# A change to a kernel

A Trainium2 kernel in raw Bass. Each change is traced through the code before it is run; then its result is given, and at the end why.

## The inputs

The reference program's inputs, by name, type and shape:

~~~text
x: float32 [16, 64, 256]
ctx_2048: float32 [16, 64, 256]
g_xattn: float32 [1]
g_ffn: float32 [1]
L0_xattn_ln_w: float32 [256]
L0_xattn_ln_b: float32 [256]
L0_xattn_wq: float32 [2048, 256]
L0_xattn_wq_scale: float32 []
L0_xattn_q_in_scale: float32 [256]
L0_xattn_wqx: float32 [2048, 256]
L0_xattn_wqx_scale: float32 []
L0_xattn_qx_in_scale: float32 [256]
L0_xattn_wk: float32 [1024, 256]
L0_xattn_wk_scale: float32 []
L0_xattn_k_in_scale: float32 [256]
L0_xattn_wv: float32 [1024, 256]
L0_xattn_wv_scale: float32 []
L0_xattn_v_in_scale: float32 [256]
L0_xattn_w_kv_x: float32 [2048, 256]
L0_xattn_qln_w: float32 [128]
L0_xattn_qln_b: float32 [128]
L0_xattn_kln_w: float32 [128]
L0_xattn_kln_b: float32 [128]
L0_xattn_qxln_w: float32 [128]
L0_xattn_qxln_b: float32 [128]
L0_xattn_kxln_w: float32 [128]
L0_xattn_kxln_b: float32 [128]
L0_xattn_wproj: float32 [256, 4096]
L0_xattn_proj_w_scale: float32 []
L0_xattn_proj_in_scale: float32 []
L0_xattn_proj_smooth: float32 [4096]
L0_ffn_router_w: float32 [16, 256]
L0_ffn_router_bias: float32 [16]
L0_ffn_Wu: float32 [16, 256, 128]
L0_ffn_Wg: float32 [16, 256, 128]
L0_ffn_Wd: float32 [16, 128, 256]
L0_ffn_Su: float32 [1, 256, 256]
L0_ffn_Sg: float32 [1, 256, 256]
L0_ffn_Sd: float32 [1, 256, 256]
~~~

## The kernel

This version passes the check below. Parts that the changes do not touch are left out, as marked.

~~~python
from contextlib import ExitStack
import numpy as np
import concourse.bass as bass
from concourse import mybir
F32 = mybir.dt.float32
F16 = mybir.dt.float16
BF16 = mybir.dt.bfloat16
U16 = mybir.dt.uint16
U32 = mybir.dt.uint32
ALU = mybir.AluOpType
ACT = mybir.ActivationFunctionType
AX = mybir.AxisListType
P = 128
NB, S, H = 16, 64, 256
TOK = NB * S
NT = TOK // P
HC = H // P
D = 128
NH, G = 16, 8
NE, TOPK, FE = 16, 2, 128
NSH = 2
NX = NE + NSH
EPS = 1e-5
FP8_MAX = 448.0
SCORE_SCALE = 1.0 / float(np.sqrt(D))
WKV_SCALE = 64.0
WF_SCALE = 16.0
NROW = 3 * NE + 1
COL = {}
# ... lines 30 to 34 left out
    COL[_name] = (_n, _n + _w)
    _n += _w
NCOL = _n
BANKS = [("k", 0), ("q", 0), ("q", 1), ("v", 0),
         ("k", 1), ("q", 2), ("q", 3), ("v", 1),
# ... lines 40 to 45 stand in the diff
    eng.wait_ge(sem, value)
def live(n, back):
    return not isinstance(n, int) or 0 <= n - back < 4 * NT
def run_steps(eng, step, between={}):
# ... lines 50 to 53 left out
            step(t, c)
# ... lines 55 to 61 stand in the diff
            return ctx.enter_context(nc.sbuf_tensor(name, shape, dt))
        def bank(name):
            return ctx.enter_context(nc.psum_tensor(name, [P, 512], F32))
        def sem(name):
            return ctx.enter_context(nc.semaphore(name))
        NU = 4
        NHT = NT // 2
        XW = 4 * HC * P
        proj_ps = [bank("proj_ps0"), bank("proj_ps1")]
        headT_ps = bank("headT_ps")
        probT_ps = bank("probT_ps")
        score_ps = bank("score_ps")
        pv_ps = [bank("pv_ps0"), bank("pv_ps1")]
        out_ps = bank("out_ps")
        wide_ps = [score_ps, out_ps, pv_ps[0], pv_ps[1]]
        xs = sb("xs", [P, NT * H], F32)
# ... lines 78 to 91 stand in the diff
        xn = rot[:, 0:4, :].rearrange("p a b -> p (a b)")
        xT = sb("xT", [P, HC, TOK], F32)
        xin = sb("xin", [P, XW], BF16)
        xpr = sb("xpr", [P, XW], F32)
# ... lines 96 to 102 stand in the diff
        reg1 = sb("reg1", [P, 2048], F32)
        reg2 = sb("reg2", [P, 2048], F32)
        prob = [reg1[:, 512 * i:512 * i + 512] for i in range(2)]
        probn = [reg1[:, 1024 + 512 * i:1536 + 512 * i] for i in range(2)]
        ctx_st = reg2[:, :]
# ... lines 108 to 115 stand in the diff
        ys = sb("ys", [P, 1024], F16)
        mx = sb("mx", [P, 8], F32)
        sm = sb("sm", [P, 8], F32)
# ... lines 119 to 136 stand in the diff
        tmv = sb("tmv", [P, NT, 2], F32)
        tw = sb("tw", [P, 8, NT], F32)
# ... lines 139 to 148 left out
        ht = [wkv_stage[:, 1024 + 512 * i:1536 + 512 * i] for i in range(2)]
        hf = [XHf[:, 4096 + 1024 * i:5120 + 1024 * i].bitcast(F32) for i in range(2)]
# ... lines 151 to 157 stand in the diff
        rws = tail[:, 1728:1760].rearrange("p (c e) -> p c e", c=HC)
        NTE = NT * NE
        ctxhf, ctxlf = [a[:, :, :].rearrange("p c t -> p (c t)").bitcast(F32) for a in (ctxh, ctxl)]
        rt = [ctxhf[:, NTE * i:NTE * (i + 1)].rearrange("p (t e) -> p t e", t=NT) for i in range(8)]
        m8 = ctxlf[:, 0:64].rearrange("p (t k) -> p t k", t=NT)
        i8 = ctxlf[:, 64:128].bitcast(U32).rearrange("p (t k) -> p t k", t=NT)
# ... lines 164 to 169 stand in the diff
        ld_x = [sem("ld_x0"), sem("ld_x1")]
        ld_cols = sem("ld_cols")
# ... lines 172 to 177 stand in the diff
        prep_done = sem("prep_done")
# ... lines 179 to 187 left out
        xclip_done = sem("xclip_done")
        xabs_done = sem("xabs_done")
# ... lines 190 to 202 stand in the diff
        achain = sem("achain")
        var_done = sem("var_done")
        log_done = sem("log_done")
        root_done = sem("root_done")
        nchain = sem("nchain")
# ... lines 208 to 214 stand in the diff
        score_done = sem("score_done")
# ... lines 216 to 220 left out
        probn_done = sem("probn_done")
        prob_hi = sem("prob_hi")
# ... lines 223 to 231 stand in the diff
        abs_done = sem("abs_done")
# ... lines 233 to 266 left out
        def _(sp):
# ... lines 268 to 271 left out
            sp.wait_ge(ld_w["k"], 16)
# ... lines 273 to 280 stand in the diff
                ge(sp, we_hi, n - 1)
                sp.dma_start(wst[par], wffn[bass.ds(e, 1), :, :].rearrange("a p n -> p (a n)")
                             if not isinstance(e, int) else wffn[e, :, :]).then_inc(we_ld[par], 16)
# ... lines 284 to 291 left out
            for t in range(NT):
                sp.wait_ge(y_ready, t + 1)
                sp.dma_start(out[t * P:(t + 1) * P, :], yo[t]).then_inc(stored, 16)
# ... lines 295 to 324 stand in the diff
                                 ctxh[:, :, :].rearrange("p c t -> p (c t)"), ALU.subtract)\
                  .then_inc(ctx_ready, 1)
            gp.wait_ge(prep_done, 1)
            def chained(sem, ins, count):
                ins.then_inc(sem, 1)
                gp.wait_ge(sem, count)
# ... lines 331 to 403 stand in the diff
                gp.dma_start(rws, rwT.rearrange("(c p) e -> p c e", p=P)).then_inc(ld_tail, 16)
            run_steps(gp, step, {NU * NT: load_tail})
            def low(n, j):
                gp.wait_ge(hid_hi, n + 1)
                ge(gp, down_done, n - 3)
                gp.tensor_tensor(hl[j % 4], hf[j % 2], hh[j % 4], ALU.subtract).then_inc(hid_lo, 1)
# ... lines 410 to 414 left out
        @block.scalar
# ... lines 416 to 421 stand in the diff
            act.activation(th[:, :], colv[:, a:a + 2], ACT.Tanh).then_inc(tanh_done, 1)
            act.preload_act_table_set("natural_log_exp_and_others")
            def root(n, src, mid, dst):
                act.wait_ge(ln_in, n + 1)
# ... lines 426 to 459 stand in the diff
                act.wait_ge(log_done, n + 1)
                act.activation(r0[:, :], vl[:, :], ACT.Exp, scale=-0.5).then_inc(root_done, 1)
            def norm_bank0(n, c):
# ... lines 463 to 474 stand in the diff
                    dst = kT[:, c % 2, :, :]
                act.activation(dst, headT_ps[:, :].rearrange("p (h t) -> p h t", h=4), ACT.Identity,
                               scale=col(kind + "w"), bias=col(kind + "b")).then_inc(headT_evac, 1)
            def expo(w, s):
# ... lines 479 to 491 stand in the diff
                if proj:
# ... lines 493 to 497 left out
                if proj:
                    evacuate(n, c, 1)
# ... lines 500 to 521 stand in the diff
                act.activation(zh[:, c, dst], z_ps[half][c][:, :], ACT.Copy)
                act.activation(zT[:, c, dst], z_ps[half][c][:, :], ACT.Copy).then_inc(z_evac, 1)
# ... lines 524 to 530 left out
            def split_hi(n, j):
                act.wait_ge(we_ld[j % 2], 16 * (n // 2 + 1) if isinstance(n, int) else 8 * (n - j % 2) + 16)
# ... lines 533 to 560 left out
            for j in range(4):
# ... lines 562 to 568 stand in the diff
                for j in range(NHT):
                    t = NHT * half + j
                    mm = pe.transpose(wide_ps[k][:, j * P:(j + 1) * P],
                                      xn[:, t * H + c * P:t * H + c * P + P], idf[:, :])
                mm.then_inc(xT_done, 1)
# ... lines 574 to 604 stand in the diff
            def head_transposes(n, c, i):
                pe.wait_ge((norm0_done, norm1_done, norm2_done)[i], n + 1)
                ge(pe, headT_evac, 3 * n + i)
                for h in range(4):
                    if i > 0:
                        dst = headT_ps[:, :].rearrange("p (g b h s) -> p g b h s", g=2, b=2, h=2)\
# ... lines 611 to 614 left out
                mm.then_inc(headT_done, 1)
            def scores(w, s):
                pe.wait_ge(headT_evac, 3 * w + 3)
                ge(pe, sub_done, w)
                for g in range(4):
                    for b in range(2):
                        mm = pe.matmul(score_ps[:, (2 * g + b) * S:(2 * g + b + 1) * S], qT[:, s, 2 * g + b, :],
# ... lines 622 to 636 stand in the diff
                    for b in range(2):
# ... lines 638 to 644 left out
                mm.then_inc(pv_done, 1)
            def output(w, u, tile):
# ... lines 647 to 649 left out
                for h in range(8):
                    mm = pe.matmul(out_ps[:, 0:H], catq[u % 2][:, h * P:(h + 1) * P], wp[:, 8 * u + h, :],
                                   start=(u == 0 and h == 0), stop=(u == NU - 1 and h == 7))
                mm.then_inc(op_done, 1)
# ... lines 654 to 660 stand in the diff
                    pe.wait_ge(z_evac, HC * half + c)
                for j in range(NHT):
                    mm = pe.transpose(z_ps[half][c][:, j * P:(j + 1) * P],
                                      xn2[half][:, j * H + c * P:j * H + c * P + P], idf[:, :])
                mm.then_inc(z_done, 1)
            def router(half):
                pe.wait_ge(z_evac, HC * (half + 1))
# ... lines 668 to 675 left out
            def step(t, c):
# ... lines 677 to 698 left out
                if heads:
                    head_transposes(n - 1, before, 1)
# ... lines 701 to 710 stand in the diff
                for j in range(NHT):
                    mm = pe.transpose(cps[0:NROW, j * P:(j + 1) * P], cbt[:, NHT * half + j, 0:NROW], idb)
                mm.then_inc(combT_done, 1)
# ... lines 714 to 782 left out
        def _(ve):
            links = [0]
            def link(ins):
                links[0] += 1
                ins.then_inc(dchain, 1)
                ve.wait_ge(dchain, links[0])
# ... lines 789 to 803 left out
            a0, b0 = COL["in_k"][0], COL["in_qx"][1]
            ve.reciprocal(sinv[:, :], colv[:, a0:b0])
            a0, b0 = COL["smooth"]
            ve.reciprocal(smi[:, :], colv[:, a0:b0])
# ... lines 808 to 820 stand in the diff
            link(ve.tensor_scalar(gate[:, 2:3], gate[:, 0:1], col("s_pin"), None, ALU.mult))
            row_stats(0, NT, ld_x)
            var, mean = tmv[:, :, 1], tmv[:, :, 0]
            ve.tensor_scalar(tw[:, 0, :], var, EPS, None, ALU.add).then_inc(ln_in, 1)
# ... lines 825 to 829 left out
            ve.tensor_scalar(tw[:, 0, :], tw[:, 5, :], EPS, None, ALU.add).then_inc(ln_in, 1)
# ... lines 831 to 834 left out
            for t in range(NT):
                ins = ve.tensor_scalar(xn[:, t * H:(t + 1) * H], xs[:, t * H:(t + 1) * H],
# ... lines 837 to 844 stand in the diff
                ve.wait_ge(clip, n + 1)
                ve.tensor_scalar(ya[:, :].bitcast(U16), y.bitcast(U16), 0x7FFF, None,
                                 ALU.bitwise_and).then_inc(absolute, 1)
                ve.wait_ge(absolute, n + 1)
                ve.tensor_scalar(ym[:, :], ya[:, :], 128.0, 3.0, ALU.mult, ALU.max).then_inc(mag, 1)
                ve.wait_ge(mag, n + 1)
                ve.tensor_tensor(ys[:, :], y, ym[:, :], ALU.add).then_inc(big, 1)
                ve.wait_ge(big, n + 1)
                if wait_free:
                    wait_free()
# ... lines 855 to 887 stand in the diff
                ve.tensor_reduce(mx[:, :], s3, AX.X, ALU.max).then_inc(max_done, 1)
                ve.wait_ge(max_done, w + 1)
                ge(ve, probn_done, w - 1)
                ve.tensor_tensor(prob[s].rearrange("p (g t) -> p g t", t=S), s3,
                                 mx[:, :].unsqueeze(2).to_broadcast([P, 8, S]),
                                 ALU.subtract).then_inc(sub_done, 1)
            def softmax_sum(w, s):
                ve.wait_ge(exp_done, w + 1)
                ve.tensor_reduce(sm[:, :], prob[s].rearrange("p (g t) -> p g t", t=S), AX.X,
                                 ALU.add).then_inc(sum_done, 1)
                ve.wait_ge(sum_done, w + 1)
                ve.reciprocal(rinv[:, s, :], sm[:, :]).then_inc(rinv_done, 1)
            def over_smooth(w, u):
# ... lines 901 to 907 left out
                ins.then_inc(y_done, 1)
# ... lines 909 to 912 left out
            def residual(t):
                ve.wait_ge(op_done, NU * (t + 1))
                xt = xs[:, bass.ds(t * H, H)]
                ve.scalar_tensor_tensor(xt, out_ps[:, 0:H], gate[:, 2:3], xt, ALU.mult, ALU.add)\
                  .then_inc(res_done, 1)
# ... lines 918 to 928 stand in the diff
                if proj:
                    stats(n, c, 0)
                    stats(n, c, 1)
# ... lines 932 to 937 stand in the diff
                    residual(t - 1)
# ... lines 939 to 949 stand in the diff
                row_stats(r.start, r.stop)
                ve.tensor_scalar(tw[:, 0, r], var[:, r], EPS, None, ALU.add).then_inc(ln_in, 1)
            def rows_scale(half):
                r = slice(NHT * half, NHT * half + NHT)
                ve.wait_ge(ln_root, 3 + half)
# ... lines 955 to 962 stand in the diff
                                           tw[:, 2, t:t + 1], tn[:, 1, t:t + 1], ALU.mult, ALU.add)
                ins.then_inc(xn_done, 1)
            def z_low(half, c):
                sl = slice(half * 512, half * 512 + 512)
                ve.wait_ge(z_evac, HC * half + c + 1)
                ve.tensor_tensor(zl[:, c, sl], zT[:, c, sl], zh[:, c, sl], ALU.subtract).then_inc(zl_done, 1)
# ... lines 969 to 1076 left out
def kernel(**inputs):
# ... lines 1078 to 1080 left out
    at = {k[len("L0_xattn_"):]: a for k, a in v.items() if k.startswith("L0_xattn_")}
# ... lines 1082 to 1087 stand in the diff
        [per_row(at[k]) for k in ("ln_w", "ln_b", "k_in_scale", "q_in_scale", "v_in_scale", "qx_in_scale",
# ... lines 1089 to 1092 left out
    rowc = np.concatenate([np.broadcast_to(ff["router_bias"][None, :], (P, NE)),
                           np.broadcast_to(np.arange(NE, dtype=np.float32)[None, :], (P, NE))], axis=1)
    sel = np.zeros((NROW, NX, P), np.float32)
# ... lines 1096 to 1101 left out
    wffn = np.concatenate([up(ff["Wu"], ff["Su"]), up(ff["Wg"], ff["Sg"]),
# ... lines 1103 to 1111 stand in the diff
    for name, a in arrays.items():
        a = np.ascontiguousarray(a)
        feed["in_" + name] = a
        args.append(nc.dram_tensor("in_" + name, a.shape, mybir.dt.from_np(a.dtype), kind="ExternalInput").ap())
    args.append(nc.dram_tensor("out_y", (TOK, H), F32, kind="ExternalOutput").ap())
# ... lines 1117 to 1119 left out
~~~

## The check

Each version is built for the chip and then run in the instruction-level simulator with its race detector on. The run must end, and the outputs must be finite and agree with the reference within bounds. A version can fail by a data race, a semaphore race, a deadlock, NaN or inf, wrong values, a read of memory that it has not written, or a refusal by the build. The simulator fills memory that was never written with NaN and refuses most reads of bytes that still belong to an earlier tile. The race detector takes semaphore waits and drains, with what follows from them, as order. Queue order serves between TensorE's matmuls and transposes, except in the row-tile case below; on another engine it does not order a compute instruction's write after an earlier compute instruction's read, whatever the distance. It also counts as data races, when nothing orders them, two engines on one PSUM bank and 32-partition quadrant, reads included; two matmuls from different row tiles of one tiling mode into one bank and quadrant; and two Pool instructions in which different Q7 cores both read or both write the same 16 partitions, the cores being counted from each operand's start partition. A wait on an engine's compute instruction covers its earlier compute instructions. Most reads of SBUF or PSUM bytes last written under another tensor's name are refused, padding included.

## Change 1, to the kernel above

~~~diff
--- before.py
+++ after.py
@@ -40,6 +40,12 @@
          ("kx", 0), ("qx", 0), ("qx", 1), ("vx", 0),
          ("kx", 1), ("qx", 2), ("qx", 3), ("vx", 1)]
 XORDER = ("k", "q", "v", "qx")
+FOLDS = [(kind, b, c) for group in (BANKS[0:4], BANKS[4:8], BANKS[8:12], BANKS[12:16])
+         for kind, b in group for c in range(2)]
+NFOLD = len(FOLDS) // 4
+ON_PE = [0]
+for _kind, _b, _c in FOLDS:
+    ON_PE.append(ON_PE[-1] + (_kind != "vx"))
 def ge(eng, sem, value):
     if isinstance(value, int) and value <= 0:
         return
@@ -55,7 +61,7 @@
     for n in range(4 * (NT - 1), 4 * NT + 4):
         between.get(n, lambda: None)()
         step(n // 4, n % 4)
-def build(nc, x, cols, rowc, ident, sel, ctxT, wkvT, wqT, wkT, wvT, wqxT, wpT, rwT, wffn, out):
+def build(nc, x, cols, rowc, ident, cen, sel, ctxT, wkvN, wqN, wkN, wvN, wqxN, wpT, rwT, wffn, out):
     ctx = ExitStack()
     with ctx:
         def sb(name, shape, dt):
@@ -78,14 +84,23 @@
         colv = sb("colv", [P, NCOL], F32)
         rowv = sb("rowv", [P, 2 * NE], F32)
         idf = sb("idf", [P, P], F32)
-        XHf = sb("XH", [P, NT * XW], F16)
-        XLf = sb("XL", [P, NT * XW], F16)
+        cenf = sb("cenf", [P, P], F32)
+        cenb = sb("cenb", [P, P], BF16)
+        idb0 = sb("idb0", [P, P], BF16)
+        arena = sb("arena", [P, 32768], F16)
+        xq = arena[:, 0:NT * XW]
+        NW = {"k": G * D, "q": NH * D, "v": G * D, "qx": NH * D}
+        whi, wlo, o = {}, {}, NT * XW
+        for part in (whi, wlo):
+            for kind in XORDER:
+                part[kind] = arena[:, o:o + HC * NW[kind]].rearrange("p (c o) -> p c o", c=HC)
+                o += HC * NW[kind]
         ctxh = sb("ctxh", [P, HC, TOK], F16)
         ctxl = sb("ctxl", [P, HC, TOK], F16)
         wkvh = sb("wkvh", [P, HC, 2 * G * D], F16)
         wkvl = sb("wkvl", [P, HC, 2 * G * D], F16)
-        wb = {"q": sb("wq_sb", [P, HC, NH * D], BF16), "k": sb("wk_sb", [P, HC, G * D], BF16),
-              "v": sb("wv_sb", [P, HC, G * D], BF16), "qx": sb("wqx_sb", [P, HC, NH * D], BF16)}
+        XHf = arena[:, 0:8192]
+        XLf = arena[:, 8192:16384]
         wp = sb("wp_sb", [P, 2 * NH, H], BF16)
         rot = sb("rot", [P, 6, 512], F32)
         raw = [[rot[:, 3 * i + b, :] for b in range(3)] for i in range(2)]
@@ -96,7 +111,6 @@
         xn2 = [xpr[:, :], rot[:, 3:5, :].rearrange("p a b -> p (a b)")]
         qT = sb("qT", [P, 2, 8, P], F32)
         kT = sb("kT", [P, 2, 4, P], F32)
-        vf = sb("vf", [P, 2, 512], F32)
         vh = sb("vh", [P, NU, 512], F16)
         vl16 = sb("vl16", [P, NU, 512], F16)
         wkv_stage = sb("wkv_stage", [P, 4096], F32)
@@ -108,8 +122,13 @@
         probT = [reg2[:, 512 * i:512 * i + 512].bitcast(F16) for i in range(2)]
         catq = [reg2[:, 1024 + 512 * i:1536 + 512 * i].bitcast(BF16) for i in range(2)]
         wkv_st = wkv_stage[:, :]
-        probs = sb("probs", [P, 2, 1024], F16)
-        idh = sb("idh", [P, P], F16)
+        wpf = wp[:, :, :].rearrange("p h o -> p (h o)")
+        wraw = {"q": wpf[:, 0:4096], "qx": wpf[:, 4096:8192],
+                "k": kT[:, :, :, :].rearrange("p a h t -> p (a h t)").bitcast(BF16),
+                "v": qT[:, 0, :, :].rearrange("p h t -> p (h t)").bitcast(BF16)}
+        wraw = {k: a.rearrange("p (h i) -> p h i", i=H) for k, a in wraw.items()}
+        wraw["kx"] = wkv_stage[:, 0:2048].rearrange("p (h i) -> p h i", i=H)
+        vx_st = wkv_stage[:, 2048:4096].rearrange("p (c o) -> p c o", c=HC)
         yv = sb("yv", [P, 1024], BF16)
         ya = sb("ya", [P, 1024], BF16)
         ym = sb("ym", [P, 1024], F16)
@@ -119,18 +138,18 @@
         rinv = sb("rinv", [P, 2, 8], F32)
         NLH = 12
         st = sb("st", [P, NLH, 6], F32)
-        mean2 = sb("mean2", [P, NLH], F32)
-        vw = sb("vw", [P, 6, NLH], F32)
+        vw = sb("vw", [P, 3, NLH], F32)
         va = sb("va", [P, NLH], F32)
         vl = sb("vl", [P, NLH], F32)
         r0 = sb("r0", [P, NLH], F32)
-        nw = sb("nw", [P, 5, NLH], F32)
+        nw = sb("nw", [P, 2, NLH], F32)
         cw = sb("cw", [P, NLH], F32)
-        cb = sb("cb", [P, NLH], F32)
         sinv = sb("sinv", [P, 4 * HC], F32)
         smi = sb("smi", [P, 2 * NH], F32)
-        lnC = sb("lnC", [P, 6, 2, NLH], F32)
+        epsc = sb("epsc", [P, 2, NLH], F32)
         lnW = sb("lnW", [P, 2, NLH], F32)
+        lnI = sb("lnI", [P, 2, NLH], F32)
+        newt = sb("newt", [P, 2, NLH], F32)
         th = sb("th", [P, 2], F32)
         gate = sb("gate", [P, 3], F32)
         tst = sb("tst", [P, NT, 6], F32)
@@ -151,7 +170,7 @@
         hh = [XHf[:, 6144 + 512 * i:6656 + 512 * i] for i in range(NS)]
         hl = [reg1[:, 256 * i:256 * i + 256].bitcast(F16) for i in range(NS)]
         yo = [wkv_stage[:, 2048 + 256 * i:2304 + 256 * i] for i in range(NT)]
-        tail = wb["qx"][:, :, :].rearrange("p c o -> p (c o)").bitcast(F32)
+        tail = arena[:, 16384:20480].bitcast(F32)
         sel_sb = tail[0:NROW, 0:NX * P // 2].bitcast(BF16).rearrange("p (e m) -> p e m", e=NX)
         combT = tail[0:NROW, 1152:1664].bitcast(BF16)
         idb = tail[:, 1664:1728].bitcast(BF16)
@@ -164,6 +183,16 @@
         i8f = ctxlf[:, 128:192].rearrange("p (t k) -> p t k", t=NT)
         rs8 = ctxlf[:, 192:216].rearrange("p (a t) -> p a t", a=3)
         cbt = ctxlf[:, 256:256 + NT * 32].bitcast(BF16).rearrange("p (t e) -> p t e", t=NT)
+        def fold_bank(j):
+            return (headT_ps, probT_ps, pv_ps[0], pv_ps[1])[j % 2 + (2 if j >= NFOLD else 0)]
+        def fold_source(j):
+            kind, b, c = FOLDS[j]
+            o = slice(512 * b, 512 * b + 512)
+            if kind == "vx":
+                return vx_st[:, c, o], WKV_SCALE, [w[:, c, G * D + 512 * b:G * D + 512 * b + 512] for w in (wkvh, wkvl)]
+            if kind == "kx":
+                return fold_bank(j)[:, :], WKV_SCALE, [w[:, c, o] for w in (wkvh, wkvl)]
+            return fold_bank(j)[:, :], col("in_" + kind, c), [w[kind][:, c, o] for w in (whi, wlo)]
         def col(name, c=0):
             a = COL[name][0] + c
             return colv[:, a:a + 1]
@@ -172,6 +201,10 @@
         ld_small = sem("ld_small")
         ld_ctx = sem("ld_ctx")
         ld_wkv = sem("ld_wkv")
+        cen_done = sem("cen_done")
+        fold_done = sem("fold_done")
+        fold_hi = sem("fold_hi")
+        fold_lo = sem("fold_lo")
         ld_w = {k: sem("ld_w" + k) for k in ("k", "q", "v", "qx")}
         ld_wp = sem("ld_wp")
         ld_tail = sem("ld_tail")
@@ -190,13 +223,8 @@
         xmag_done = sem("xmag_done")
         xbig_done = sem("xbig_done")
         xgrid_done = sem("xgrid_done")
-        xpr_done = sem("xpr_done")
-        xhi_done = sem("xhi_done")
-        xs_ready = sem("xs_ready")
         ctx_hi = sem("ctx_hi")
         ctx_ready = sem("ctx_ready")
-        wkv_hi = sem("wkv_hi")
-        wkv_ready = sem("wkv_ready")
         proj_done = sem("proj_done")
         proj_evac = sem("proj_evac")
         bn_done = sem("bn_done")
@@ -208,7 +236,6 @@
         coef_done = sem("coef_done")
         norm0_done = sem("norm0_done")
         norm1_done = sem("norm1_done")
-        scale2_done = sem("scale2_done")
         norm2_done = sem("norm2_done")
         headT_done = sem("headT_done")
         headT_evac = sem("headT_evac")
@@ -223,9 +250,7 @@
         prob_lo = sem("prob_lo")
         v_hi = sem("v_hi")
         v_lo = sem("v_lo")
-        idh_done = sem("idh_done")
         probT_done = sem("probT_done")
-        probT_evac = sem("probT_evac")
         pv_done = sem("pv_done")
         y_done = sem("y_done")
         clip_done = sem("clip_done")
@@ -273,8 +298,7 @@
             sp.dma_start(ctx_st.rearrange("p (c t) -> p c t", c=HC),
                          ctxT.rearrange("(c p) t -> p c t", p=P)).then_inc(ld_ctx, 16)
             sp.wait_ge(ld_w["q"], 16)
-            sp.dma_start(wkv_st.rearrange("p (c t) -> p c t", c=HC),
-                         wkvT.rearrange("(c p) t -> p c t", p=P)).then_inc(ld_wkv, 16)
+            sp.dma_start(wkv_st, wkvN).then_inc(ld_wkv, 16)
             sp.wait_ge(proj_done, 4 * NU * NT)
             def load(e, n, par):
                 ge(sp, we_lo, n - 1)
@@ -295,30 +319,18 @@
             sp.wait_ge(stored, 16 * NT)
         @block.gpsimd
         def _(gp):
-            for k, w in (("k", wkT), ("q", wqT), ("v", wvT), ("qx", wqxT)):
-                gp.dma_start(wb[k][:, :, :], w.rearrange("(c p) o -> p c o", p=P)).then_inc(ld_w[k], 16)
-            gp.dma_start(wp[:, :, :], wpT.rearrange("(h p) o -> p h o", p=P)).then_inc(ld_wp, 16)
-            def tile_of(buf, T):
-                return buf[:, bass.ds(T * XW, XW)]
+            for k, w in (("k", wkN), ("q", wqN), ("v", wvN), ("qx", wqxN)):
+                gp.dma_start(wraw[k].rearrange("p h i -> p (h i)"), w).then_inc(ld_w[k], 16)
+            def load_output_weights():
+                gp.wait_ge(fold_done, ON_PE[4 * NFOLD])
+                gp.dma_start(wp[:, :, :], wpT.rearrange("(h p) o -> p h o", p=P)).then_inc(ld_wp, 16)
             def inputs_over_scale(T):
                 gp.wait_ge(xT_evac, 4)
-                ge(gp, xpr_done, T)
+                ge(gp, xgrid_done, T)
                 gp.tensor_tensor(xin[:, :].rearrange("p (j c t) -> p j c t", j=4, c=HC),
                                  xT[:, :, bass.ds(T * P, P)].unsqueeze(1).to_broadcast([P, 4, HC, P]),
                                  sinv[:, :].rearrange("p (j c) -> p j c", j=4).unsqueeze(3)
                                  .to_broadcast([P, 4, HC, P]), ALU.mult).then_inc(xin_done, 1)
-            def inputs_times_scale(T):
-                gp.wait_ge(xgrid_done, T + 1)
-                ge(gp, xs_ready, T)
-                a0 = COL["in_k"][0]
-                gp.tensor_tensor(xpr[:, :].rearrange("p (n t) -> p n t", t=P),
-                                 xin[:, :].rearrange("p (n t) -> p n t", t=P),
-                                 colv[:, a0:a0 + 4 * HC].unsqueeze(2).to_broadcast([P, 4 * HC, P]),
-                                 ALU.mult).then_inc(xpr_done, 1)
-            def inputs_low(T):
-                gp.wait_ge(xhi_done, T + 1)
-                gp.tensor_tensor(tile_of(XLf, T), xpr[:, :], tile_of(XHf, T),
-                                 ALU.subtract).then_inc(xs_ready, 1)
             def context_low():
                 gp.wait_ge(ctx_hi, 1)
                 gp.tensor_tensor(ctxl[:, :, :].rearrange("p c t -> p (c t)"), ctx_st,
@@ -331,73 +343,50 @@
             def variance(n, x):
                 gp.wait_ge(bn_done, n + 1)
                 ge(gp, coef_done, n)
-                even, odd = st[:, :, 1], st[:, :, 4]
-                gp.tensor_tensor(mean2[:, :], even, odd, ALU.add)
                 gp.tensor_tensor(vw[:, 0, :], st[:, :, 2], st[:, :, 5], ALU.add)
-                chained(achain, gp.tensor_tensor(vw[:, 1, :], even, odd, ALU.subtract), 4 * n + 1)
-                gp.tensor_tensor(vw[:, 3, :], vw[:, 0, :], lnC[:, 0, x, :], ALU.mult)
-                chained(achain, gp.tensor_tensor(vw[:, 2, :], vw[:, 1, :], vw[:, 1, :], ALU.mult), 4 * n + 2)
-                chained(achain, gp.tensor_tensor(vw[:, 4, :], vw[:, 2, :], lnC[:, 1, x, :], ALU.mult),
-                        4 * n + 3)
-                chained(achain, gp.tensor_tensor(vw[:, 5, :], vw[:, 3, :], vw[:, 4, :], ALU.add), 4 * n + 4)
-                gp.tensor_tensor(va[:, :], vw[:, 5, :], lnC[:, 2, x, :], ALU.add).then_inc(var_done, 1)
-            def coefficients(n, x):
+                chained(achain, gp.tensor_tensor(vw[:, 1, :], st[:, :, 1], st[:, :, 1], ALU.mult), 2 * n + 1)
+                gp.tensor_tensor(vw[:, 0, :], vw[:, 0, :], epsc[:, x, :], ALU.add)
+                chained(achain, gp.tensor_scalar(vw[:, 2, :], vw[:, 1, :], float(D), None, ALU.mult), 2 * n + 2)
+                gp.tensor_tensor(va[:, :], vw[:, 2, :], vw[:, 0, :], ALU.add).then_inc(var_done, 1)
+                gp.wait_ge(var_done, n + 1)
+                gp.tensor_tensor(vw[:, 1, :], va[:, :], newt[:, 0, :], ALU.mult)
+            def coefficients(n):
                 gp.wait_ge(root_done, n + 1)
-                chained(nchain, gp.tensor_tensor(nw[:, 0, :], va[:, :], r0[:, :], ALU.mult), 5 * n + 1)
-                chained(nchain, gp.tensor_tensor(nw[:, 1, :], nw[:, 0, :], r0[:, :], ALU.mult), 5 * n + 2)
-                chained(nchain, gp.tensor_tensor(nw[:, 2, :], nw[:, 1, :], lnC[:, 3, x, :], ALU.mult),
-                        5 * n + 3)
-                gp.tensor_tensor(nw[:, 4, :], mean2[:, :], lnC[:, 5, x, :], ALU.mult)
-                chained(nchain, gp.tensor_tensor(nw[:, 3, :], nw[:, 2, :], lnC[:, 4, x, :], ALU.add),
-                        5 * n + 4)
+                chained(nchain, gp.tensor_tensor(nw[:, 0, :], vw[:, 1, :], r0[:, :], ALU.mult), 3 * n + 1)
+                chained(nchain, gp.tensor_tensor(nw[:, 1, :], nw[:, 0, :], r0[:, :], ALU.mult), 3 * n + 2)
+                chained(nchain, gp.tensor_tensor(nw[:, 0, :], nw[:, 1, :], newt[:, 1, :], ALU.add), 3 * n + 3)
                 ge(gp, norm0_done, n)
                 ge(gp, norm1_done, n)
                 ge(gp, norm2_done, n)
-                chained(nchain, gp.tensor_tensor(cw[:, :], nw[:, 3, :], r0[:, :], ALU.mult), 5 * n + 5)
-                gp.tensor_tensor(cb[:, :], nw[:, 4, :], cw[:, :], ALU.mult).then_inc(coef_done, 1)
-            def norm_bank2(n, c):
-                r = raw[c % 2][2].rearrange("p (h d) -> p h d", d=D)
+                gp.tensor_tensor(cw[:, :], nw[:, 0, :], r0[:, :], ALU.mult).then_inc(coef_done, 1)
+            def norm_bank(n, c, i):
+                r = raw[c % 2][i].rearrange("p (h d) -> p h d", d=D)
                 gp.wait_ge(coef_done, n + 1)
-                gp.tensor_tensor(r, r, cw[:, 8:12].unsqueeze(2).to_broadcast([P, 4, D]), ALU.mult)\
-                  .then_inc(scale2_done, 1)
-                gp.wait_ge(scale2_done, n + 1)
-                gp.tensor_tensor(r, r, cb[:, 8:12].unsqueeze(2).to_broadcast([P, 4, D]), ALU.add)\
-                  .then_inc(norm2_done, 1)
+                gp.tensor_tensor(r, r, cw[:, 4 * i:4 * i + 4].unsqueeze(2).to_broadcast([P, 4, D]), ALU.mult)\
+                  .then_inc((norm0_done, norm1_done, norm2_done)[i], 1)
             def normalise(w, s):
                 gp.wait_ge(rinv_done, w + 1)
-                ge(gp, prob_lo, w - 1)
+                ge(gp, probT_done, w - 1)
                 gp.tensor_tensor(probn[s].rearrange("p (g t) -> p g t", t=S),
                                  prob[s].rearrange("p (g t) -> p g t", t=S),
                                  rinv[:, s, :].unsqueeze(2).to_broadcast([P, 8, S]),
                                  ALU.mult).then_inc(probn_done, 1)
-            def prob_low(w, s):
-                gp.wait_ge(prob_hi, w + 1)
-                gp.tensor_tensor(probs[:, s, 512:1024], probn[s], probs[:, s, 0:512],
-                                 ALU.subtract).then_inc(prob_lo, 1)
-            def value_low(n, c):
-                gp.wait_ge(v_hi, n + 1)
-                gp.tensor_tensor(vl16[:, c, :], vf[:, c % 2, :], vh[:, c, :], ALU.subtract).then_inc(v_lo, 1)
-            def split_inputs(n, t, c):
-                if c == 0 and live(n, -NU):
-                    inputs_over_scale(t + 1)
-                if c == 1 and live(n, -NU):
-                    inputs_times_scale(t + 1)
-                if c == 2 and live(n, -NU):
-                    inputs_low(t + 1)
             def step(t, c):
                 n = NU * t + c
                 proj, attend = live(n, 0), live(n, 2)
                 if attend:
                     normalise(n - 2, c % 2)
-                    prob_low(n - 2, c % 2)
                 if proj:
                     variance(n, c // 2)
-                    value_low(n, c)
-                    coefficients(n, c // 2)
-                    split_inputs(n, t, c)
-                    norm_bank2(n, c)
+                    coefficients(n)
+                    norm_bank(n, c, 1)
+                    norm_bank(n, c, 2)
+                if c == 0 and live(n, -NU):
+                    inputs_over_scale(t + 1)
                 if isinstance(n, int) and n == 0:
                     context_low()
+                if isinstance(n, int) and n == 2:
+                    load_output_weights()
             def load_tail():
                 gp.wait_ge(proj_done, 4 * NU * NT)
                 gp.dma_start(tail[0:NROW, 0:NX * P // 2].bitcast(BF16), sel).then_inc(ld_tail, 16)
@@ -416,6 +405,7 @@
         def _(act):
             act.dma_start(colv[:, :], cols).then_inc(ld_cols, 16)
             act.dma_start(idf[:, :], ident).then_inc(ld_small, 16)
+            act.dma_start(cenf[:, :], cen).then_inc(ld_small, 16)
             act.dma_start(rowv[:, :], rowc).then_inc(ld_small, 16)
             act.wait_ge(ld_cols, 16)
             a = COL["g_x"][0]
@@ -426,34 +416,38 @@
                 act.activation(mid, src, ACT.Ln).then_inc(ln_mid, 1)
                 act.wait_ge(ln_mid, n + 1)
                 act.activation(dst, mid, ACT.Exp, scale=-0.5).then_inc(ln_root, 1)
+            act.wait_ge(ld_small, 48)
+            act.activation(cenb[:, :], cenf[:, :], ACT.Copy)
+            act.activation(idb0[:, :], idf[:, :], ACT.Copy).then_inc(cen_done, 1)
+            act.wait_ge(prep_done, 1)
             root(0, tw[:, 0, :], tw[:, 1, :], tw[:, 2, :])
             root(1, tw[:, 0, :], tw[:, 1, :], tw[:, 2, :])
+            def fold_high(j):
+                if FOLDS[j][0] == "vx":
+                    act.wait_ge(ld_wkv, 16)
+                else:
+                    act.wait_ge(fold_done, ON_PE[j + 1])
+                src, scale, (dst, _) = fold_source(j)
+                act.activation(dst, src, ACT.Copy, scale=scale).then_inc(fold_hi, 1)
+            for j in range(2):
+                fold_high(j)
             for k in range(4):
                 half, c = k // HC, k % HC
                 act.wait_ge(xT_done, k + 1)
                 act.activation(xT[:, c, half * 512:half * 512 + 512], wide_ps[k][:, :], ACT.Identity,
                                scale=col("lnw", c), bias=col("lnb", c)).then_inc(xT_evac, 1)
-            def context_weights_high():
-                act.wait_ge(ld_wkv, 16)
-                act.activation(wkvh[:, :, :].rearrange("p c t -> p (c t)"), wkv_st, ACT.Copy,
-                               scale=WKV_SCALE).then_inc(wkv_hi, 1)
-            def inputs_high(T):
-                act.wait_ge(xpr_done, T + 1)
-                act.activation(XHf[:, bass.ds(T * XW, XW)], xpr[:, :], ACT.Copy).then_inc(xhi_done, 1)
-            inputs_high(0)
+            for j in range(2, NFOLD):
+                fold_high(j)
             def evacuate(n, c, i):
                 act.wait_ge(proj_done, 4 * n + i + 1)
                 ge(act, headT_done, 3 * (n - 2) + i + 1)
                 act.activation(raw[c % 2][i], proj_ps[i % 2][:, :], ACT.Copy).then_inc(proj_evac, 1)
-            def evacuate_values(t, c):
+            def values_high(t, c):
                 n = NU * t + c
                 act.wait_ge(proj_done, 4 * n + 4)
-                ge(act, v_lo, n - 1)
+                ge(act, pv_done, n - 3)
                 scale = col("s_v") if c < 2 else 1.0 / WKV_SCALE
-                act.activation(vf[:, c % 2, :], proj_ps[1][:, :], ACT.Copy, scale=scale).then_inc(proj_evac, 1)
-                act.wait_ge(proj_evac, 4 * n + 4)
-                ge(act, pv_done, n - 3)
-                act.activation(vh[:, c, :], vf[:, c % 2, :], ACT.Copy).then_inc(v_hi, 1)
+                act.activation(vh[:, c, :], proj_ps[1][:, :], ACT.Copy, scale=scale).then_inc(v_hi, 1)
             def roots(n):
                 act.wait_ge(var_done, n + 1)
                 act.activation(vl[:, :], va[:, :], ACT.Ln).then_inc(log_done, 1)
@@ -463,12 +457,14 @@
                 act.wait_ge(coef_done, n + 1)
                 for h in range(4):
                     r = raw[c % 2][0][:, h * D:(h + 1) * D]
-                    ins = act.activation(r, r, ACT.Identity, scale=cw[:, h:h + 1], bias=cb[:, h:h + 1])
+                    ins = act.activation(r, r, ACT.Copy, scale=cw[:, h:h + 1])
                 ins.then_inc(norm0_done, 1)
             def heads_out(n, c, i):
                 kind, b = BANKS[4 * c + i]
                 act.wait_ge(headT_done, 3 * n + i + 1)
                 ge(act, score_done, n - 1)
+                if isinstance(n, int) and n == 0 and i == 0:
+                    act.wait_ge(fold_done, 2 * NFOLD)
                 if kind in ("q", "qx"):
                     dst = qT[:, c % 2, 4 * (b % 2):4 * (b % 2) + 4, :]
                 else:
@@ -479,13 +475,9 @@
                 act.wait_ge(sub_done, w + 1)
                 act.activation(prob[s], prob[s], ACT.Exp, scale=SCORE_SCALE).then_inc(exp_done, 1)
             def prob_high(w, s):
-                act.wait_ge(probn_done, w + 1)
-                ge(act, probT_done, w - 1)
-                act.activation(probs[:, s, 0:512], probn[s], ACT.Copy).then_inc(prob_hi, 1)
-            def prob_out(w, s):
                 act.wait_ge(probT_done, w + 1)
                 ge(act, pv_done, w - 1)
-                act.activation(probT[s].bitcast(F32), probT_ps[:, :], ACT.Copy).then_inc(probT_evac, 1)
+                act.activation(probT[s][:, 0:512], probT_ps[:, :], ACT.Copy).then_inc(prob_hi, 1)
             def step(t, c):
                 n, before = NU * t + c, (c - 1) % NU
                 proj, heads, attend = live(n, 0), live(n, 1), live(n, 2)
@@ -500,22 +492,19 @@
                     evacuate(n, c, 2)
                 if heads:
                     heads_out(n - 1, before, 0)
-                if attend:
-                    prob_high(n - 2, c % 2)
+                if proj:
+                    roots(n)
                 if heads:
                     heads_out(n - 1, before, 1)
                 if proj:
-                    evacuate_values(t, c)
+                    values_high(t, c)
                 if heads:
                     heads_out(n - 1, before, 2)
                 if attend:
-                    prob_out(n - 2, c % 2)
-                if proj:
-                    roots(n)
-                if isinstance(n, int) and n == 0:
-                    context_weights_high()
-                if proj and c == 2 and live(n, -NU):
-                    inputs_high(t + 1)
+                    prob_high(n - 2, c % 2)
+                if isinstance(n, int) and n < 3:
+                    for j in range(NFOLD * (n + 1), NFOLD * (n + 2)):
+                        fold_high(j)
             def z_out(half, c):
                 act.wait_ge(z_done, HC * half + c + 1)
                 dst = slice(half * 512, half * 512 + 512)
@@ -562,7 +551,21 @@
                 expert(2 * NX - 4 + j, j, ahead=(j == 0))
         @block.tensor
         def _(pe):
-            pe.wait_ge(ld_small, 32)
+            def fold(j):
+                kind, b, c = FOLDS[j]
+                if kind == "vx":
+                    return
+                ge(pe, fold_lo, j - 1)
+                pe.wait_ge(ld_wkv if kind == "kx" else ld_w[kind], 16)
+                m = cenf if kind == "kx" else idb0 if kind == "v" else cenb
+                for h in range(4):
+                    mm = pe.matmul(fold_bank(j)[:, h * D:(h + 1) * D],
+                                   wraw[kind][:, 4 * b + h, c * P:c * P + P], m[:, :], start=True, stop=True)
+                mm.then_inc(fold_done, 1)
+            pe.wait_ge(ld_small, 48)
+            pe.wait_ge(cen_done, 1)
+            for j in range(2):
+                fold(j)
             for k in range(4):
                 half, c = k // HC, k % HC
                 pe.wait_ge(xn_done, half + 1)
@@ -574,31 +577,31 @@
             def project(t, c, i):
                 kind, b = BANKS[4 * c + i]
                 n = NU * t + c
-                ge(pe, proj_evac, 4 * n + i - 1)
+                if i == 1:
+                    ge(pe, v_lo, n)
+                else:
+                    ge(pe, proj_evac, 3 * n + (0, 0, 1, 2)[i])
                 ps = proj_ps[i % 2][:, :]
                 first = isinstance(t, int) and t == 0
+                if first:
+                    pe.wait_ge(fold_lo, FOLDS.index((kind, b, 1)) + 1)
+                k = 0
                 if kind in ("kx", "vx"):
                     if first:
                         pe.wait_ge(ctx_ready, 1)
-                        pe.wait_ge(wkv_ready, 1)
                     o = (G * D if kind == "vx" else 0) + 512 * b
-                    parts = [(ctxh, wkvh), (ctxh, wkvl), (ctxl, wkvh)]
-                    k = 0
-                    for a, w in parts:
+                    for a, w in ((ctxh, wkvh), (ctxh, wkvl), (ctxl, wkvh)):
                         for ch in range(HC):
                             lhs = a[:, ch, bass.ds(t * P, P)]
                             mm = pe.matmul(ps, lhs, w[:, ch, o:o + 512], start=(k == 0), stop=(k == 5))
                             k += 1
                 else:
                     j = XORDER.index(kind)
-                    pe.wait_ge(xs_ready, t + 1)
-                    if first:
-                        pe.wait_ge(ld_w[kind], 16)
-                    k = 0
-                    for a in (XHf, XLf):
-                        for ch in range(HC):
-                            lhs = a[:, bass.ds(t * XW + (j * HC + ch) * P, P)]
-                            mm = pe.matmul(ps, lhs, wb[kind][:, ch, 512 * b:512 * b + 512],
+                    pe.wait_ge(xgrid_done, t + 1)
+                    for ch in range(HC):
+                        lhs = xq[:, bass.ds(t * XW + (j * HC + ch) * P, P)]
+                        for w in (whi, wlo):
+                            mm = pe.matmul(ps, lhs, w[kind][:, ch, 512 * b:512 * b + 512],
                                            start=(k == 0), stop=(k == 3))
                             k += 1
                 mm.then_inc(proj_done, 1)
@@ -622,15 +625,16 @@
                                        kT[:, s, g, b * S:(b + 1) * S], start=True, stop=True)
                 mm.then_inc(score_done, 1)
             def prob_transposes(w, s):
-                pe.wait_ge(prob_lo, w + 1)
-                ge(pe, probT_evac, w)
-                ps = probT_ps[:, :].bitcast(F16)
-                for g in range(8):
-                    mm = pe.transpose(ps[:, g * P:(g + 1) * P], probs[:, s, g * P:(g + 1) * P], idh[:, :])
+                pe.wait_ge(probn_done, w + 1)
+                ge(pe, prob_lo, w)
+                for g in range(4):
+                    mm = pe.transpose(probT_ps[:, g * P:(g + 1) * P], probn[s][:, g * P:(g + 1) * P], idf[:, :])
                 mm.then_inc(probT_done, 1)
             def values(w, u):
-                pe.wait_ge(probT_evac, w + 1)
+                pe.wait_ge(prob_lo, w + 1)
                 pe.wait_ge(v_lo, w + 1)
+                if isinstance(w, int) and w == 0:
+                    pe.wait_ge(fold_lo, 4 * NFOLD)
                 ge(pe, y_done, w)
                 pT = probT[u % 2]
                 for g in range(4):
@@ -654,7 +658,8 @@
             def z_transposes(half, c):
                 pe.wait_ge(xn_done, 3 + half)
                 if half == 0 and c == 0:
-                    pe.wait_ge(proj_evac, 4 * NU * NT)
+                    pe.wait_ge(proj_evac, 3 * NU * NT)
+                    pe.wait_ge(v_lo, NU * NT)
                 if half == 1 and c == 0:
                     pe.wait_ge(res_done, NT)
                 if half == 1:
@@ -701,10 +706,14 @@
                     head_transposes(n - 1, before, 2)
                 if attend:
                     prob_transposes(n - 2, c % 2)
+                if isinstance(n, int) and n < 3:
+                    for j in range(NFOLD * (n + 1), NFOLD * (n + 2)):
+                        fold(j)
                 if isinstance(n, int) and n == NU - 1:
                     pe.wait_ge(ld_wp, 16)
+            for j in range(2, NFOLD):
+                fold(j)
             pe.wait_ge(xT_evac, 4)
-            pe.wait_ge(idh_done, 1)
             def comb_transposes(half):
                 pe.wait_ge(comb_done, half + 1)
                 cps = combT_ps[half][:, :].bitcast(BF16)
@@ -808,13 +817,13 @@
             for x, h0, h1, scale in ((0, 0, 4, "s_k"), (0, 4, NLH, "s_q"), (1, 4, NLH, "s_qx")):
                 ve.tensor_copy(lnW[:, x, h0:h1], col(scale).to_broadcast([P, h1 - h0]))
             link(ve.memset(lnW[:, 1, 0:4], 1.0 / WKV_SCALE))
-            ve.memset(lnC[:, 2, :, :], EPS)
-            ve.memset(lnC[:, 5, :, :], -0.5)
-            link(ve.tensor_scalar(lnC[:, 0, :, :], lnW[:, :, :], 1.0 / D, None, ALU.mult))
-            link(ve.tensor_tensor(lnC[:, 0, :, :], lnC[:, 0, :, :], lnW[:, :, :], ALU.mult))
-            ve.tensor_scalar(lnC[:, 1, :, :], lnC[:, 0, :, :], D / 4.0, None, ALU.mult)
-            ve.tensor_scalar(lnC[:, 3, :, :], lnW[:, :, :], -0.5, None, ALU.mult)
-            ve.tensor_scalar(lnC[:, 4, :, :], lnW[:, :, :], 1.5, None, ALU.mult).then_inc(prep_done, 1)
+            ve.memset(newt[:, 0, :], -0.5)
+            ve.memset(newt[:, 1, :], 1.5)
+            link(ve.reciprocal(lnI[:, :, :], lnW[:, :, :]))
+            link(ve.tensor_tensor(lnI[:, :, :], lnI[:, :, :], lnI[:, :, :], ALU.mult))
+            ve.tensor_scalar(epsc[:, :, :], lnI[:, :, :], D * EPS, None, ALU.mult)
+            a0, b0 = COL["qw"][0], COL["kxw"][1]
+            ve.tensor_scalar(colv[:, a0:b0], colv[:, a0:b0], float(np.sqrt(D)), None, ALU.mult).then_inc(prep_done, 1)
             ve.wait_ge(tanh_done, 1)
             ve.tensor_scalar(gate[:, 0:1], th[:, 0:1], col("s_proj"), None, ALU.mult)
             link(ve.tensor_scalar(gate[:, 1:2], th[:, 1:2], 1.0 / WF_SCALE, None, ALU.mult))
@@ -837,8 +846,12 @@
                                        tn[:, 0, t:t + 1], tn[:, 1, t:t + 1], ALU.mult, ALU.add)
                 if t % NHT == NHT - 1:
                     ins.then_inc(xn_done, 1)
-            ve.wait_ge(ld_small, 32)
-            ve.tensor_copy(idh[:, :], idf[:, :]).then_inc(idh_done, 1)
+            def fold_low(j):
+                ve.wait_ge(fold_hi, j + 1)
+                src, scale, (high, low) = fold_source(j)
+                ve.scalar_tensor_tensor(low, src, scale, high, ALU.mult, ALU.subtract).then_inc(fold_lo, 1)
+            for j in range(2):
+                fold_low(j)
             def to_grid(y, q, sems, n, wait_free=None):
                 clip, absolute, mag, big, grid = sems
                 ve.tensor_scalar(y, y, FP8_MAX, -FP8_MAX, ALU.min, ALU.max).then_inc(clip, 1)
@@ -855,33 +868,31 @@
                 ve.tensor_tensor(q, ys[:, :], ym[:, :], ALU.subtract).then_inc(grid, 1)
             def inputs_to_grid(T):
                 ve.wait_ge(xin_done, T + 1)
-                to_grid(xin[:, :], xin[:, :], (xclip_done, xabs_done, xmag_done, xbig_done, xgrid_done), T)
+                to_grid(xin[:, :], xq[:, bass.ds(T * XW, XW)], (xclip_done, xabs_done, xmag_done, xbig_done, xgrid_done), T)
             in3 = xin[:, :].rearrange("p (j c t) -> p j c t", j=4, c=HC)
             ve.wait_ge(xT_evac, HC)
             ve.tensor_tensor(in3, xT[:, :, 0:P].unsqueeze(1).to_broadcast([P, 4, HC, P]),
                              sinv[:, :].rearrange("p (j c) -> p j c", j=4).unsqueeze(3)
                              .to_broadcast([P, 4, HC, P]), ALU.mult).then_inc(xin_done, 1)
             inputs_to_grid(0)
-            ve.wait_ge(xgrid_done, 1)
-            a0 = COL["in_k"][0]
-            ve.tensor_tensor(xpr[:, :].rearrange("p (n t) -> p n t", t=P),
-                             xin[:, :].rearrange("p (n t) -> p n t", t=P),
-                             colv[:, a0:a0 + 4 * HC].unsqueeze(2).to_broadcast([P, 4 * HC, P]),
-                             ALU.mult).then_inc(xpr_done, 1)
-            ve.wait_ge(xhi_done, 1)
-            ve.tensor_tensor(XLf[:, 0:XW], xpr[:, :], XHf[:, 0:XW], ALU.subtract).then_inc(xs_ready, 1)
+            for j in range(2, NFOLD):
+                fold_low(j)
             def stats(n, c, i):
-                ve.wait_ge(proj_evac, 4 * n + i + 1)
+                ve.wait_ge(proj_evac, 3 * n + i + 1)
                 for h in range(4):
                     ins = ve.bn_stats(st[:, 4 * i + h, :], raw[c % 2][i][:, h * D:(h + 1) * D])
                 if i == 2:
                     ins.then_inc(bn_done, 1)
-            def norm_bank1(n, c):
-                ve.wait_ge(coef_done, n + 1)
-                for h in range(4):
-                    r, k = raw[c % 2][1][:, h * D:(h + 1) * D], 4 + h
-                    ins = ve.tensor_scalar(r, r, cw[:, k:k + 1], cb[:, k:k + 1], ALU.mult, ALU.add)
-                ins.then_inc(norm1_done, 1)
+            def prob_low(w, s):
+                ve.wait_ge(prob_hi, w + 1)
+                ve.tensor_tensor(probT[s][:, 512:1024], probT_ps[:, :], probT[s][:, 0:512],
+                                 ALU.subtract).then_inc(prob_lo, 1)
+            def values_low(t, c):
+                n = NU * t + c
+                ve.wait_ge(v_hi, n + 1)
+                scale = col("s_v") if c < 2 else 1.0 / WKV_SCALE
+                ve.scalar_tensor_tensor(vl16[:, c, :], proj_ps[1][:, :], scale, vh[:, c, :], ALU.mult,
+                                        ALU.subtract).then_inc(v_lo, 1)
             def softmax_in(w, s):
                 s3 = score_ps[:, :].rearrange("p (g t) -> p g t", t=S)
                 ve.wait_ge(score_done, w + 1)
@@ -918,11 +929,10 @@
             def step(t, c):
                 n, before = NU * t + c, (c - 1) % NU
                 proj, heads, attend = live(n, 0), live(n, 1), live(n, 2)
+                if live(n, 3):
+                    prob_low(n - 3, (c - 3) % 2)
                 if attend:
                     softmax_in(n - 2, c % 2)
-                if heads:
-                    norm_bank1(n - 1, before)
-                if attend:
                     softmax_sum(n - 2, c % 2)
                 if live(n, 3):
                     over_smooth(n - 3, (c - 3) % NU)
@@ -932,6 +942,8 @@
                     stats(n, c, 2)
                 if live(n, 3):
                     quantise(n - 3, (c - 3) % NU)
+                if proj:
+                    values_low(t, c)
                 if proj and c == 1 and live(n, -NU):
                     inputs_to_grid(t + 1)
                 if c == 3 and live(n, NU):
@@ -939,11 +951,9 @@
                 if isinstance(n, int) and n == 0:
                     ve.wait_ge(ld_ctx, 16)
                     ve.tensor_copy(ctxh[:, :, :].rearrange("p c t -> p (c t)"), ctx_st).then_inc(ctx_hi, 1)
-                if isinstance(n, int) and n == 1:
-                    ve.wait_ge(wkv_hi, 1)
-                    ve.scalar_tensor_tensor(wkvl[:, :, :].rearrange("p c t -> p (c t)"), wkv_st, WKV_SCALE,
-                                            wkvh[:, :, :].rearrange("p c t -> p (c t)"), ALU.mult,
-                                            ALU.subtract).then_inc(wkv_ready, 1)
+                if isinstance(n, int) and n < 3:
+                    for j in range(NFOLD * (n + 1), NFOLD * (n + 2)):
+                        fold_low(j)
             def rows_in(half):
                 r = slice(NHT * half, NHT * half + NHT)
                 ve.wait_ge(res_done, NHT * (half + 1))
@@ -955,8 +965,6 @@
                 newton(tw[:, 2, r], tw[:, 0, r], tw[:, 4, r], tw[:, 5, r])
                 link(ve.scalar_tensor_tensor(tn[:, 1, r], mean[:, r], -1.0, tw[:, 2, r], ALU.mult, ALU.mult))
             def rows_out(half):
-                if half == 0:
-                    ve.wait_ge(xs_ready, NT)
                 for j in range(NHT):
                     t = NHT * half + j
                     ins = ve.tensor_scalar(xn2[half][:, j * H:(j + 1) * H], xs[:, t * H:(t + 1) * H],
@@ -1082,6 +1090,10 @@
     ff = {k[len("L0_ffn_"):]: a for k, a in v.items() if k.startswith("L0_ffn_")}
     def per_row(a):
         return np.ascontiguousarray(a.reshape(-1, P).T)
+    def by_head(w):
+        return w.reshape(-1, D, H).transpose(1, 0, 2).reshape(D, -1)
+    def by_chunk(w):
+        return w.reshape(HC, P, -1).transpose(1, 0, 2).reshape(P, -1)
     def everywhere(a):
         return np.broadcast_to(a.reshape(1, 1), (P, 1))
     cols = np.concatenate(
@@ -1103,9 +1115,11 @@
                            np.concatenate([ff["Wd"], ff["Sd"][0].reshape(NSH, FE, H)], axis=0)], axis=2)
     arrays = {
         "x": v["x"].reshape(TOK, H), "cols": cols, "rowc": rowc, "ident": np.eye(P, dtype=np.float32),
+        "cen": np.eye(P, dtype=np.float32) - np.float32(1.0 / D),
         "sel": sel.reshape(NROW, NX * P), "ctxT": v["ctx_2048"].reshape(TOK, H).T,
-        "wkvT": at["w_kv_x"].T, "wqT": at["wq"].T, "wkT": at["wk"].T, "wvT": at["wv"].T,
-        "wqxT": at["wqx"].T, "wpT": at["wproj"].T, "rwT": ff["router_w"].T, "wffn": wffn,
+        "wkvN": np.concatenate([by_head(at["w_kv_x"][:G * D]), by_chunk(at["w_kv_x"][G * D:].T)], axis=1),
+        "wqN": by_head(at["wq"]), "wkN": by_head(at["wk"]), "wvN": by_head(at["wv"]),
+        "wqxN": by_head(at["wqx"]), "wpT": at["wproj"].T, "rwT": ff["router_w"].T, "wffn": wffn,
     }
     nc = bacc.Bacc("TRN2", target_bir_lowering=False, num_devices=1)
     feed, args = {}, []
~~~

### Trace

1. Hunks in order.
 - FOLDS (32 entries), NFOLD = 8 and ON_PE are added; `build` takes `cen` and head-ordered weights.
 - `XH`, `XL` and `wb` become `arena` with `xq`, `whi`, `wlo`; `cenf`, `cenb`, `idb0` are new; `vf`, `probs`, `idh` go.
 - Raw weights are staged in `wp`, `kT`, `qT` and `wkv_stage`. `vw` shrinks to 3 rows and `nw` to 2; `epsc`, `lnI`, `newt` replace `lnC`; `mean2` and `cb` go.
 - `tail` moves. `fold_bank` uses `headT_ps`, `probT_ps`, `pv_ps`. Semaphores `cen_done`, `fold_done`, `fold_hi`, `fold_lo` are added and others removed.
 - Pool: input rescaling is gone, `variance` and `coefficients` are shorter, `norm_bank` covers banks 1 and 2.
 - ScalarE: `fold_high`, `values_high`, `prob_high`; `roots` moves earlier.
 - TensorE: `fold`, new projection waits, fp32 probability transposes.
 - VectorE: preparation, `fold_low`, `prob_low`, `values_low`. The host arrays change to match.

2. Space. `arena` is 65536 bytes per partition. It replaces 32768 for XH and XL and 24576 for `wb`, so it adds 8192. `cenf`, `cenb`, `idb0` add 1024. `vf`, `probs`, `idh` free 8448. The small statistics tensors free 960 and add 288. The net growth is 96 bytes. Inside the arena, `xq` takes 8192 elements, `whi` 8192 to 20480 and `wlo` 20480 to 32768, an exact fit.

3. Do the formulas hold? Centred weights make each head's mean zero, so even mean = -odd mean, and the sum of squares is M2e + M2o + 128·me². The code forms that plus D·EPS/w². Its inverse root lacks a factor sqrt(D), which `colv[:, a0:b0]` supplies. The column order between `qw` and `kxw` is in omitted lines, so whether biases fall inside is not visible. Newton gives (1.5 - 0.5·va·r0²)·r0, as intended. 127/128 and -1/128 are exact in bf16.

4. Fold banks. `ge(pe, fold_lo, j - 1)` frees fold j-2, the same bank. For j = 8 the bank is `pv_ps[0]`; its earlier transposed x was read before `xT_evac` 4, on which TensorE has waited. Head transposes into `headT_ps` come after the first projection's waits, up to `fold_lo` 8 for ("v", 0), so folds 0 to 7 are out of that bank and of `probT_ps`. `values` at w = 0 waits for `fold_lo` 32 before `pv_ps` is reused.

5. Staged weights. `kT` and `qT` hold k and v weights until fold 15. `heads_out` at n = 0, i = 0 waits `fold_done` 16, and TensorE issues folds 8 to 15 in step 0 with no need of that head output. Both kinds are finished there. The `wp` load waits ON_PE[32] = 28 (32 less four vx entries). The last of those folds are in TensorE step 2; Pool reaches that wait after its own step-2 work, and TensorE waits for `ld_wp` only in step 3. No cycle is found.

6. Projection banks. For n = 0 no release is needed at i = 0 or 1; i = 2 waits `proj_evac` 1 and i = 3 waits 2. At n = 5 the values are `proj_evac` 15, `v_lo` 5, `proj_evac` 16 and 17. At n = 31, `v_lo` 31 and `proj_evac` 93, 94, 95. Bank 1 at i = 1 was last read by `values_low` of n-1, which `v_lo` n counts. ScalarE and VectorE read bank 1 in turn through `v_hi`. Each bank has its release.

7. Probabilities. `prob_high` reads `probT_ps`, then `prob_low` waits `prob_hi`; the next transpose waits `prob_lo` w. The high part fills 0:512 and the low part 512:1024, the old layout. `probT` lies over `ctx_st`, but the first write follows `probn_done` 1, issued on Pool after `context_low`; the later Pool waits in `variance` and `coefficients` of n = 1 cover that earlier instruction.

8. Pool statistics at n = 0. `vw[:, 0]` is written, then `vw[:, 1]` chained to `achain` 1, which covers both. `vw[:, 0]` is rewritten, then `vw[:, 2]` is chained to 2. `va` carries `var_done`, and `gp.wait_ge(var_done, n + 1)` orders its read. Then comes `gp.tensor_tensor(vw[:, 1, :], va[:, :], newt[:, 0, :], ALU.mult)`, with no increment.

9. Is that last write ordered before its reader? The next Pool engine instruction is `nw[:, 0] = vw[:, 1] * r0`, behind only `gp.wait_ge(root_done, n + 1)`. ScalarE raises `root_done` after Ln and Exp, whose chain starts at `var_done` n+1, that is at the `va` write before the `vw[:, 1]` write. A wait covers earlier compute instructions, not later ones. Step order puts `variance(n)` and `coefficients(n)` side by side, so nothing else intervenes. For n = 0 the values are `var_done` 1, `root_done` 1, and the first later self-wait, `nchain` 1, comes after the read. The same holds at n = 5 (`root_done` 6, next `nchain` 16) and n = 31.

10. Could the Pool queue supply the order? The Trainium skill's GPSIMD engine page says the next Pool instruction is not held for the previous one's completion; its stale-read case needs a different core, and here each core reads its own partitions. The chip might therefore return good data. The check, however, takes order from semaphore waits and drains, with queue order serving TensorE. The replaced code covered every such dependence: `nw[:, 4]` by the `nchain` 5n+4 wait, and `norm_bank2` by its self-wait on `scale2_done`. The read in step 9 has no such cover.

11. Remaining places. Writing `vw[:, 1]` at n+1 after its read at n is covered by `nchain` 3n+1. `va` is next written after `nchain` and `root_done`, covering its readers. `ld_small` is raised by three DMAs and awaited at 48. `epsc` and `newt` are read after `prep_done`. `xq` tiles are disjoint and gated by `xgrid_done`. ScalarE writes `cenb` before `idb0`, whose increment covers both.

12. Weighing. The unordered write and read of `vw[:, 1]` on Pool occurs at the first step and on every schedule. The values would probably be right, so a detector report should precede any numerical trouble. The remaining doubt is whether back-to-back same-core Pool accesses are accepted, and the unseen column order. The forecast is a data race.

Verdict before the run: it fails with a data race (chance of passing: 24 in 100).

### Result

The version failed with a data race.

~~~text
RaceCondition: Single-core race (core 0)
READ(vw) without proper synchronization with prior op WRITE(vw) which is Pool instruction #15, but this READ is only synchronized with Pool instructions through #14.
Prior Instruction I-150 :  PL TensorTensor wait:S[var_done]>=1 out=[dt.float32@vw_set+12:[[36, 128], [1, 12]]] in=[dt.float32@va_set:[[12, 128], [1, 12]], dt.float32@newt_set:[[24, 128], [1, 12]]] op=AluOpType.mult 
Current Instruction I-152 :  PL TensorTensor wait:S[root_done]>=1 out=[dt.float32@nw_set:[[24, 128], [1, 12]]] in=[dt.float32@vw_set+12:[[36, 128], [1, 12]], dt.float32@r0_set:[[12, 128], [1, 12]]] op=AluOpType.mult  update:S[nchain]++1
~~~

## Trying a fix

Step 9 found this fault. Pool instruction #15, the `vw[:, 1, :]` write from `va` and `newt`, raises nothing. The `nw[:, 0, :]` read waits only for `root_done` 1, a chain that starts at `var_done` 1, so it is covered through #14. The write needs its own awaited count.

~~~diff
--- before.py
+++ after.py
@@ -345,10 +345,10 @@
                 ge(gp, coef_done, n)
                 gp.tensor_tensor(vw[:, 0, :], st[:, :, 2], st[:, :, 5], ALU.add)
-                chained(achain, gp.tensor_tensor(vw[:, 1, :], st[:, :, 1], st[:, :, 1], ALU.mult), 2 * n + 1)
+                chained(achain, gp.tensor_tensor(vw[:, 1, :], st[:, :, 1], st[:, :, 1], ALU.mult), 3 * n + 1)
                 gp.tensor_tensor(vw[:, 0, :], vw[:, 0, :], epsc[:, x, :], ALU.add)
-                chained(achain, gp.tensor_scalar(vw[:, 2, :], vw[:, 1, :], float(D), None, ALU.mult), 2 * n + 2)
+                chained(achain, gp.tensor_scalar(vw[:, 2, :], vw[:, 1, :], float(D), None, ALU.mult), 3 * n + 2)
                 gp.tensor_tensor(va[:, :], vw[:, 2, :], vw[:, 0, :], ALU.add).then_inc(var_done, 1)
                 gp.wait_ge(var_done, n + 1)
-                gp.tensor_tensor(vw[:, 1, :], va[:, :], newt[:, 0, :], ALU.mult)
+                chained(achain, gp.tensor_tensor(vw[:, 1, :], va[:, :], newt[:, 0, :], ALU.mult), 3 * n + 3)
             def coefficients(n):
                 gp.wait_ge(root_done, n + 1)
~~~

Pool now waits for the product itself before `coefficients` reads it. `achain` rises three times per step, so 3n+1, 3n+2 and 3n+3 match every n, including the loop. The wait needs only `va`, already complete, so it adds no cycle, and no space changes. What remains is a second fault hidden by this early stop: the column order behind the scaled `colv` range, or a fold or probability hazard. The printed waits there look complete. Chance of passing: 80 in 100.

The patched version passed the check.

The run confirms that awaiting the product before `coefficients` reads it removes the race, and that the stop hid no second fault this check finds; the patched version was not run on a chip. The patch cures the fault. No Pool instruction stands between the new wait and the `root_done` wait, so no part of the change and no overlap with other Pool work is given up.

## Why change 1 failed

The deciding rule is the check's: off TensorE, order comes from waits and drains, and a wait on an engine's compute instruction covers that instruction and its earlier compute instructions, not the next.

Before the change, `coefficients` formed `va * r0` in one instruction after `root_done`. Its Pool input `va` was the very write that `var_done` counted, so the ScalarE round trip covered it.

The renumbering belongs to the cure. With the old `2 * n + 1`, the n = 1 wait for 3 would already be met by the third increment of step 0.

Chip harm is unclear. The Trainium skill's GPSIMD engine page measures stale reads across different cores, while here each core reads partitions it wrote itself. The ScalarE round trip likely leaves time as well.

The trace in hindsight. The forecast was right, and step 9 decided it. The result settles the doubt left in step 12: the detector does report a back-to-back Pool write and read of the same bytes that no wait or drain orders, also where each core reads its own partitions. Step 3 rested partly on the left-out column order, which it said. The failing run leaves that open; the patched version leaves those lines alone and passes, so the column range gives values within the bounds. Step 10's remark that the chip "might therefore return good data" was an inference and was not run.

To carry over. When an instruction on an engine other than TensorE is moved to a place after the one whose semaphore starts a round trip through another engine, and its own engine reads its result after that round trip, check that some wait covers the moved write too. The returning wait covers only what came up to the counted instruction.
